# A change to a kernel

A Trainium2 kernel in raw Bass. Each change is traced through the code before it is run; then its result is given, and at the end why.

## The inputs

From the reference program:

~~~python
kernel_name = 'mk_flamingo_gated_d4_seqx_r8_6d53f1'
~~~

The reference program's inputs, by name, type and shape:

~~~text
x: float32 [16, 256, 128]
ctx_1024: float32 [16, 64, 128]
mask_Bx1xSxS2_ik1: int32 [16, 1, 256, 64]
g_xattn: float32 [4]
g_ffn: float32 [4]
L0_xattn_WQ: float32 [16, 128, 64]
L0_xattn_WK: float32 [16, 128, 64]
L0_xattn_WV: float32 [16, 128, 64]
L0_xattn_WO: float32 [1024, 128]
L0_ffn_weight: float32 [128, 128]
L0_ffn_bias: float32 [128]
L0_ffn_delta_w: float32 [128, 4]
L0_ffn_delta_act: float32 [1]
L1_xattn_Wv: float32 [8, 8]
L1_xattn_Wk: float32 [8, 8]
L1_xattn_Wq: float32 [8, 8]
L1_ffn_proj: float32 [128, 16]
L1_ffn_C1: float32 [16, 64]
L1_ffn_Win1: float32 [129, 64]
L1_ffn_Wout1: float32 [512, 64]
L1_ffn_C2: float32 [16, 64]
L1_ffn_Win2: float32 [513, 64]
L1_ffn_Wout2: float32 [128, 64]
L2_xattn_w_sim: float32 [384]
L2_xattn_b_sim: float32 [1]
L2_xattn_W_qv: float32 [512, 128]
L2_xattn_b_qv: float32 [128]
L2_ffn_input_ids: int32 [2, 64]
L2_ffn_gate_w: float32 [16, 128]
L2_ffn_gate_b: float32 [16]
L2_ffn_w13: float32 [16, 128, 128]
L2_ffn_w2: float32 [16, 128, 64]
L2_ffn_w13_s: float32 [128, 128]
L2_ffn_w2_s: float32 [128, 64]
L3_xattn_Wq: float32 [128, 128]
L3_xattn_bq: float32 [128]
L3_xattn_Wk: float32 [128, 128]
L3_xattn_bk: float32 [128]
L3_xattn_Wv: float32 [128, 128]
L3_xattn_bv: float32 [128]
L3_xattn_Wp: float32 [128, 128]
L3_xattn_bp: float32 [128]
L3_ffn_Wg: float32 [128, 8]
L3_ffn_W_in: float32 [8, 128, 512]
L3_ffn_W_out: float32 [8, 256, 128]
~~~

## The kernel

This version passes the check below. Parts that the changes do not touch are left out, as marked.

~~~python
import concourse.bass as bass
from concourse import mybir
from contextlib import ExitStack
class Steps:
    def __init__(self, eng, sem):
        self.eng, self.sem, self.n, self.base = eng, sem, 0, 0
    def __call__(self, ins):
        ins.then_inc(self.sem, 1)
        self.n += 1
        self.eng.wait_ge(self.sem, self.base + self.n)
    def loop(self, start, end, per, body):
        before = self.n
        with self.eng.Fori(start, end) as i:
# ... lines 14 to 17 left out
def flamingo_stack(nc, A, out):
    f32, bf16, i32, u32 = mybir.dt.float32, mybir.dt.bfloat16, mybir.dt.int32, mybir.dt.uint32
    ALU, ACT, AX = mybir.AluOpType, mybir.ActivationFunctionType, mybir.AxisListType
    MUL, ADD, SUB, MAX, MIN = ALU.mult, ALU.add, ALU.subtract, ALU.max, ALU.min
    ds = bass.ds
    B, S, D, T = 16, 256, 128, 64
    NT = B * S // 128
    H, HD = 16, D // 16
    TPG = 4
    NG = NT // TPG
    BPG = TPG * 128 // S
    GW = TPG * 128
    HT = H * T
# ... lines 31 to 34 left out
    NE3, F3, TOP3 = 8, 256, 2
    CAP3 = -(-TOP3 * B * S * 5 // (4 * NE3))
    ROUND = 1.5 * 2 ** 22
    ctx = ExitStack()
    with ctx:
# ... lines 40 to 48 left out
        big_a, big_b = sb("big_a", [128, B * HT]), sb("big_b", [128, B * HT])
# ... lines 50 to 54 left out
        xnT = sb("xnT", [128, 2, GW])
# ... lines 56 to 88 left out
        psum = ctx.enter_context(nc.psum_tensor("bank", [128, 8 * 512], f32))
        bank = [psum[:, 512 * i:512 * (i + 1)] for i in range(8)]
# ... lines 91 to 119 left out
        class Front:
            def __init__(self):
                self.xn, self.xT, self.xT_evac = sem("front_xn"), sem("front_xT"), sem("front_xT_evac")
                self.lg, self.lg_evac = sem("front_lg"), sem("front_lg_evac")
                self.lgT, self.lgT_evac = sem("front_lgT"), sem("front_lgT_evac")
        att_sems, narrow = Att(), Narrow()
        front_sems = Front()
# ... lines 127 to 132 left out
        ent_z, ent_root, ent_delta, ent_sqrt, routed = (sem("ent_z"), sem("ent_root"), sem("ent_delta"),
                                                       sem("ent_sqrt"), sem("routed"))
# ... lines 135 to 141 left out
        e = type("L2Experts", (), {name: sem(f"e_{name}") for name in (
            "c4", "cT", "cT_evac", "h", "silu", "act", "o", "o_read", "routed")})
        k3 = type("L3Experts", (), {name: sem(f"k_{name}") for name in (
            "h", "gelu", "act", "o", "acc", "p", "oh", "prefix", "max", "exp", "routed")})
        dma_w = [sem(f"dma_late{n}") for n in range(4)]
        COL_W1, COL_W3, COL_W2, COL_IN1, COL_IN2, COL_BQ, COL_BK, COL_BSIM = range(8)
        ROW_L0, ROW_QV, ROW_P = range(3)
        region = [NT * 128]
        def late(parts, *shape):
            n = 1
            for k in shape:
                n *= k
            start, region[0] = region[0], region[0] + n
            v = big_b[0:parts, start:start + n]
            names = " ".join("abc"[:len(shape)])
            return v.rearrange(f"p ({names}) -> p {names}", **dict(zip("abc", shape))) if len(shape) > 1 else v
        def scratch(store, at, parts, *shape):
            n = 1
            for k in shape:
                n *= k
            v = store[0:parts, at:at + n]
            names = " ".join("abc"[:len(shape)])
            return v.rearrange(f"p ({names}) -> p {names}", **dict(zip("abc", shape))) if len(shape) > 1 else v
        ctxN = scratch(big_a, 10240, T, B, D)
        xnT_all = big_b[:, 0:NT * 128]
        proj1, win1, wout1T = late(128, E1), late(128, 2, R1), late(128, 2, 128)
        win2, wout2T, cc = late(128, 4, R1), late(128, D), late(48, 2, R1)
        wqv = late(128, 4, D)
        gatewT, w13, w2T = late(128, NE2), late(128, 2, (NE2 + 2) * F2), late(128, NE2 // 2 + 1, D)
        wg3, w_in3, w_out3 = late(128, NE3), late(128, NE3, 2 * F3), late(128, 2 * NE3, D)
        late_loads = [[(proj1, A["proj1"]), (win2, A["win2"])],
                      [(wqv, A["wqv"]), (ctxN, A["ctxN"])],
                      [(gatewT, A["gatewT"]), (w13, A["w13"]), (w2T, A["w2T"])],
                      [(wg3, A["wg3"]), (w_in3, A["w_in3"]), (w_out3, A["w_out3"])]]
        for half in range(2):
            rows_h = slice(64 * half, 64 * half + 64)
            late_loads[0] += [(win1[:, half], A["win1"]), (wout2T[rows_h], A["wout2T"]),
                              (wout1T[rows_h], A["wout1T"].rearrange("r (u h d) -> r u h d", u=2, h=2)[:, :, half]),
                              (cc[0:E1, half], A["c1"]), (cc[32:32 + E1, half], A["c2"])]
        p4, p4T, prT = scratch(big_a, 0, 128, TPG, T), scratch(big_a, 512, T, GW), scratch(big_a, 1024, 128, GW)
        m1, rs4, wt, hc = (scratch(big_a, 1536, 128, NT), scratch(big_a, 1568, 128, 2, TPG), scratch(big_a, 1584, 128, 2, 2),
                           scratch(big_a, 1600, 128, 2))
        ew, mrow, wb = scratch(big_a, 1664, 2, S), scratch(big_a, 1920, 2, 4), scratch(big_a, 2048, 128, 2, D)
        u2, g2, rb = scratch(att, 0, T, B, D), scratch(att, 2048, 128, B * T), scratch(att, 3072, 1, B * T)
        mx8, ix8f = scratch(big_a, 4352, 128, NT, 8), scratch(big_a, 4864, 128, NT, 8)
        ix8 = big_a[:, 4608:4864].bitcast(u32).rearrange("p (t k) -> p t k", k=8)
        comb3 = att[:, 0:768].bitcast(bf16).rearrange("p (t k) -> p t k", t=NT)
        c4 = att[:, 768:1024].bitcast(bf16).rearrange("p (j k) -> p j k", j=TPG)
        cT = att[0:3 * NE2, 1024:1280].bitcast(bf16)
        sg, act2 = scratch(att, 1280, 128, 2, GW), scratch(att, 2304, 128, 2, GW)
        pr, idx2, val2 = scratch(big_a, 0, 128, NT, NE3), scratch(big_a, 768, 128, 2, NT), scratch(big_a, 832, 128, 2, NT)
        onehot_b = big_a[:, 896:1152].bitcast(bf16)
# ... lines 194 to 200 stand in the diff
        qT = att[:, 2 * HT + 512:2 * HT + 1024].rearrange("p (n s) -> p n s", n=2)
        oF = att[:, 2 * HT:2 * HT + 512].rearrange("p (c s) -> p c s", c=2)
        vz = vals[:, 0:4, :].rearrange("p a d -> p (a d)").rearrange("p (n k e) -> p n k e", n=2, k=8)
        keys_mid = att[:, 0:B * T]
        zs, z, ztmp, s1, s2, et1, et2, scan0 = (scratch(big_a, 512 * k, 128, NT, E1) for k in range(8))
        small = scratch(big_a, 4096, 128, 8, NT)
        a4, aT = scratch(big_a, 4352, 128, TPG, 128), scratch(big_a, 4864, 48, GW)
        g1s, g2s, z1s, z2s = (scratch(big_a, 5376 + 512 * k, 128, GW) for k in range(4))
        hT = scratch(big_a, 8192, 128, 4, GW)
        block = ctx.enter_context(nc.Block())
        w0 = big_b[:, 0:4 * 16 * 128].rearrange("p (w h d) -> p w h d", w=4, h=H)
        wqT, wkT, wvT, wo = (w0[0:64, k] for k in range(4))
        wqkT = big_b[:, 4 * 2048:5 * 2048].rearrange("p (h d) -> p h d", h=H)
        g0 = big_a[:, :].rearrange("p (b n) -> p b n", b=B)
        g1, g3 = (store[:, 0:B * HT // 2].rearrange("p (b n) -> p b n", b=B) for store in (big_b, big_a))
        @block.sync
        def _(sp):
            for dst, src in ((wkT, "wkT0"), (wqT, "wqT0")):
                sp.dma_start(dst, A[src]).then_inc(dma_wqk, 16)
            for dst, src in ((wvT, "wvT0"), (wo, "wo0")):
                sp.dma_start(dst, A[src]).then_inc(dma_wvo, 16)
            sp.dma_start(ctxT[:, :], A["ctxT"]).then_inc(dma_ctx, 16)
            for dst, src in ((head_of, "head_of"), (tg, "gates"), (ident, "ident"), (identb, "identb"), (spread3, "spread3"),
                             (tri, "tri"), (onesb, "onesb"), (causal, "causal")):
                sp.dma_start(dst[:, :], A[src]).then_inc(dma_const, 16)
            for half in range(2):
                sp.dma_start(negI[64 * half:64 * half + 64, :], A["negI"][:, 0:HT // 2]).then_inc(dma_const, 16)
            for r in range(4):
                for part in range(2):
                    at = 32 * r + 4 * part
                    sp.dma_start(sel[at:at + 4, :], A["spread3"][0:4, 0:4 * T]).then_inc(dma_const, 16)
            sp.dma_start(x[:, :, :], A["x"]).then_inc(dma_x, 16)
            sp.dma_start(wblk[:, :, :], A["blk1"]).then_inc(dma_blk, 16)
            for k, (dst, src) in enumerate(((deltas, "deltas"), (kconst, "kconst"), (rows, "rows"), (colb, "colb"),
                                            (gateb, "gateb"), (vbias3, "vbias3"), (wq0, "wq0"), (wp3, "wp3"))):
                sp.dma_start(dst[:], A[src]).then_inc(dma_late, 16)
            sp.dma_start(pbias3[:, :], A["rows"][:, ROW_P, :].broadcast_to([128, D])).then_inc(dma_bias, 16)
            sp.wait_ge(layer_done, 1)
            for half in range(2):
                sp.dma_start(mask_int[64 * half:64 * half + 64, :].rearrange("p (b s) -> p b s", b=B),
                             A["mask"]).then_inc(dma_mask, 16)
            sp.wait_ge(layer_done, 3)
            for n, loads in enumerate(late_loads):
                for dst, src in loads:
                    sp.dma_start(dst, src).then_inc(dma_w[n], 16)
            sp.dma_start(wblk[:, :, :], A["blk3"]).then_inc(dma_blk, 16)
            with sp.Fori(0, NG) as g:
                sp.wait_ge(k3.acc, NE3 * g + NE3)
                sp.dma_start(out[:, ds(TPG * g, TPG), :], x[:, ds(TPG * g, TPG), :]).then_inc(dma_out, 16)
            sp.wait_ge(dma_out, 16 * NG)
        @block.tensor
        def _(pe):
# ... lines 253 to 269 left out
            def attention0(s, G):
# ... lines 271 to 357 left out
                with pe.Fori(1, B - 2) as b:
# ... lines 359 to 505 left out
            def quantised_ffn():
# ... lines 507 to 527 left out
                with pe.Fori(1, NG - 1) as g:
                    turn(g)
                turn(NG - 1, last=True)
            def front(call, w, n_out):
                s = front_sems
# ... lines 533 to 538 left out
                def pair(u, first=False, last=False):
                    for q in range(2):
                        g = 2 * u + q
                        pe.wait_ge(s.xT_evac, NG * call + g + 1)
                        nc.tensor.matmul(bank[2 + q][0:n_out, :], w, xnT_all[:, ds(g * GW, GW)],
# ... lines 544 to 546 left out
                    for q in range(2):
                        ng = NG * call + 2 * u + q
                        pe.wait_ge(s.lgT_evac, ng + 1)
                        if not first:
                            pe.wait_ge(s.lg_evac, ng - 1)
# ... lines 552 to 558 left out
                with pe.Fori(1, NG // 2 - 1) as u:
                    pair(u)
                pair(NG // 2 - 1, last=True)
            def mumoe():
# ... lines 563 to 567 left out
                def rank1(g):
                    nc.tensor.matmul(bank[3][:, :], win1.rearrange("p k r -> p (k r)"), xnT_all[:, ds(g * GW, GW)],
# ... lines 570 to 618 left out
                with pe.Fori(2, NG - 1) as g:
# ... lines 620 to 718 left out
            def experts2():
# ... lines 720 to 726 left out
                def up(q, g, c, first=False):
                    r = (q * NC + c) % 2
                    if not (first and c < 2):
                        pe.wait_ge(e.act, NC * g + c - 1)
                    for k in range(2):
                        mm = nc.tensor.matmul(bank[3 * r + k][:, :], w13[:, k, c * 128:(c + 1) * 128],
                                              xnT_all[:, ds(g * GW, GW)], start=True, stop=True)
                    if c < NC - 1:
                        if c == 0:
                            pe.wait_ge(e.cT_evac, g + 1)
                        mm = nc.tensor.matmul(bank[3 * r + 2][:, :], spread3[:, c * 128:(c + 1) * 128], cT,
                                              start=True, stop=True)
                    mm.then_inc(e.h, 1)
                def down(q, g, c, first=False):
                    r, w = (q * NC + c) % 2, 128 if c < NC - 1 else F2
                    pe.wait_ge(e.act, NC * g + c + 1)
                    if c == 0 and not first:
                        pe.wait_ge(e.o_read, g)
                    for j in range(TPG):
                        mm = nc.tensor.matmul(bank[6][:, j * 128:(j + 1) * 128], act2[0:w, r, j * 128:(j + 1) * 128],
                                              w2T[0:w, c], start=(c == 0 and j == 0), stop=(c == NC - 1 and j == TPG - 1))
                    if c == NC - 1:
                        mm.then_inc(e.o, 1)
                def turn(q, g, first=False, last=False):
                    up(q, g, 0, first)
                    if not first:
                        down(1 - q, g - 1, NC - 1)
                    for c in range(1, NC):
                        up(q, g, c, first)
                        down(q, g, c - 1, first)
                        if c == NC - 2 and not last:
                            gate_transposes(g + 1)
                gate_transposes(0)
                turn(0, 0, first=True)
                turn(1, 1)
                with pe.Fori(1, NG // 2 - 1) as u:
                    turn(0, 2 * u)
                    turn(1, 2 * u + 1)
                turn(0, NG - 2)
                turn(1, NG - 1, last=True)
                down(1, NG - 1, NC - 1)
            def experts3():
                def prefix_sums():
                    pe.wait_ge(k3.oh, 1)
                    nc.tensor.matmul(bank[6][:, :], tri[:, :], onehot_b, start=True, stop=True)
                    nc.tensor.matmul(bank[7][:, :], onesb[:, :], onehot_b, start=True, stop=True).then_inc(k3.prefix, 1)
                def turn(g, first=False):
                    tokens = xnT_all[:, ds(g * GW, GW)]
                    def up(ex):
                        for f in range(2):
                            n = 2 * ex + f
                            r = n % 3
                            if n >= 3:
                                pe.wait_ge(k3.act, 2 * NE3 * g + n - 2)
                            elif not first:
                                pe.wait_ge(k3.act, 2 * NE3 * g - (0, 2, 1)[n])
                            for k in range(2):
                                c = k * F3 + f * 128
                                mm = nc.tensor.matmul(bank[2 * r + k][:, :], w_in3[:, ex, c:c + 128], tokens,
                                                      start=True, stop=True)
                            mm.then_inc(k3.h, 1)
                    def down(ex):
                        pe.wait_ge(k3.act, 2 * NE3 * g + 2 * ex + 2)
                        if not (first and ex < 2):
                            pe.wait_ge(k3.acc, NE3 * g + ex - 1)
# ... lines 792 to 807 stand in the diff
                with pe.Fori(1, NG) as g:
                    turn(g)
            fold_layer0()
            pe.wait_ge(dma_const, 18 * 16)
            pe.wait_ge(kernel0_evac, 8 + 2 * H)
            layer1_keys()
            pe.wait_ge(keys_evac, 4)
            attention0(att_sems, g0)
            pe.wait_ge(layer_done, 1)
            quantised_ffn()
            pe.wait_ge(layer_done, 2)
            pe.wait_ge(g_built, B)
            pe.wait_ge(mask_done, 1)
            narrow_attention(1, narrow, g1)
            pe.wait_ge(layer_done, 3)
            pe.wait_ge(dma_w[0], 12 * 16)
            front(0, proj1, E1)
            similarity_tables()
            mumoe()
            pe.wait_ge(layer_done, 4)
            similarity_attention()
            pe.wait_ge(layer_done, 5)
            pe.wait_ge(dma_blk, 32)
            layer3_keys()
            pe.wait_ge(dma_w[2], 3 * 16)
            pe.wait_ge(keys_evac, 6)
            front(1, gatewT, NE2)
            experts2()
            pe.wait_ge(layer_done, 6)
            pe.wait_ge(g_built, 2 * B)
            narrow_attention(3, narrow, g3)
            pe.wait_ge(layer_done, 7)
            pe.wait_ge(dma_w[3], 3 * 16)
            front(2, wg3, NE3)
            experts3()
        @block.scalar
        def _(act):
            step = Steps(act, act_step)
            def fold_weights():
                for n in range(0, 8, 2):
                    act.wait_ge(kernel0_mm, n + 1)
                    act.wait_ge(kernel0_evac, n)
                    src = bank[n][:, :]
                    if n < 4:
                        nc.scalar.copy(wqkT[:, 4 * n:4 * n + 4], src.rearrange("p (h d) -> p h d", h=4)).then_inc(kernel0_evac, 1)
                    else:
                        m = 2 * (n - 4)
                        for par in range(2):
                            cp = nc.scalar.copy(wvo[:, par, m:m + 2],
                                                src.rearrange("p (c q d) -> p c q d", c=2, q=2)[:, :, par])
                        cp.then_inc(kernel0_evac, 1)
            def layer0_keys():
                for n in range(0, 2 * H, 2):
                    act.wait_ge(kernel0_mm, 8 + n + 1)
                    act.wait_ge(kernel0_evac, 8 + n)
                    nc.scalar.copy(g0[:, 8 * (n % 2):8 * (n % 2) + 8, (n // 2) * T:(n // 2 + 1) * T],
                                   bank[n % 8][:, :].rearrange("p (b t) -> p b t", b=8)).then_inc(kernel0_evac, 1)
            def attention0(s):
                scale = 64 ** -0.5
                def feature_evac(b):
                    act.wait_ge(s.xT, b + 1)
                    nc.scalar.copy(xnT[:, 0, 0:S], bank[6][:, 0:S]).then_inc(s.xT_evac, 1)
                def maxima_evac(b):
                    act.wait_ge(s.nmT, b + 1)
                    nc.scalar.copy(nsplitT[:, :, :], bank[6][0:2 * H, 256:384].bitcast(bf16)
# ... lines 873 to 879 left out
                def evacuations(b, ahead=2):
                    nc.scalar.activation(warm[:, 0:1], tg[0:1, 0:1], ACT.Exp)
                    for r in range(2):
                        act.wait_ge(s.v, 2 * b + r + 1)
                        nc.scalar.copy(vals[:, 4 * r:4 * r + 4], bank[4 + r][:, :].rearrange("p (c d) -> p c d", c=4)) \
                            .then_inc(s.v_evac, 1)
                    for k in range(4):
# ... lines 887 to 889 left out
                        nc.scalar.copy(probsT[:, k // 2, (k % 2) * 512:(k % 2 + 1) * 512], bank[4 + k % 2][:, :]) \
# ... lines 891 to 900 left out
                with act.Fori(1, B - 2) as b:
# ... lines 902 to 906 left out
            def narrow_attention(L, s, scale):
                wide, t0 = L == 3, 0 if L == 1 else B
                def feature_evac(b):
                    act.wait_ge(s.xT, t0 + b + 1)
                    nc.scalar.copy(xnT[:, b % 2, 0:S], bank[6][:, 0:S]).then_inc(s.xT_evac, 1)
# ... lines 912 to 915 left out
                def maxima_evac(b):
                    act.wait_ge(s.nmT, t0 + b + 1)
                    nc.scalar.copy(msplitT[:, :], bank[4][:, 0:128].bitcast(bf16)).then_inc(s.nmT_evac, 1)
# ... lines 919 to 923 left out
                def output_evac(b):
                    act.wait_ge(s.o, t0 + b + 1)
                    nc.scalar.copy(oF.rearrange("p c s -> p (c s)"), bank[7]).then_inc(s.o_evac, 1)
                def turned_evac(b):
                    act.wait_ge(s.yT, b + 1)
                    nc.scalar.copy(xnT[:, 0, S:2 * S], bank[6][:, S:2 * S]).then_inc(s.yT_evac, 1)
# ... lines 930 to 947 left out
            def layer1_keys():
                for n in range(4):
                    act.wait_ge(keys_mm, n + 1)
                    nc.scalar.copy((keys_mid if n < 2 else khat)[:, (n % 2) * 512:(n % 2 + 1) * 512],
# ... lines 952 to 955 left out
            def quantised_ffn():
                act.wait_ge(wq_T, 1)
                nc.scalar.copy(wq0T[:, :], bank[2][:, 0:128]).then_inc(wq_evac, 1)
                with act.Fori(0, NG) as g:
                    act.wait_ge(q_xT, g + 1)
                    nc.scalar.copy(xnT[:, 0], bank[0][:, :]).then_inc(q_xT_evac, 1)
            def front(call, n_out):
                s = front_sems
                def features(u):
                    for q in range(2):
                        g = 2 * u + q
                        act.wait_ge(s.xT, NG * call + g + 1)
                        nc.scalar.copy(xnT_all[:, ds(g * GW, GW)], bank[q][:, :]).then_inc(s.xT_evac, 1)
                def pair(u, last=False):
                    for q in range(2):
                        act.wait_ge(s.lgT, NG * call + 2 * u + q + 1)
                        nc.scalar.copy(lgT[0:n_out, q], bank[2 + q][0:n_out, :]).then_inc(s.lgT_evac, 1)
                    if not last:
                        features(u + 1)
                    for q in range(2):
                        g = 2 * u + q
                        act.wait_ge(s.lg, NG * call + g + 1)
                        nc.scalar.copy(lg[:, ds(TPG * g, TPG), 0:n_out],
                                       bank[4 + q][:, 0:TPG * n_out].rearrange("p (j e) -> p j e", j=TPG)) \
                            .then_inc(s.lg_evac, 1)
                features(0)
                with act.Fori(0, NG // 2 - 1) as u:
                    pair(u)
                pair(NG // 2 - 1, last=True)
            def mumoe():
                def gate_evac(g):
                    act.wait_ge(r_aT, g + 1)
                    nc.scalar.copy(aT, bank[0][0:48, :]).then_inc(r_aT_evac, 1)
                def rank_gates(g, k):
                    act.wait_ge(r_g, g + 1)
                    nc.scalar.copy((g1s, g2s)[k], bank[1 + k][:, :]).then_inc(r_g_evac, 1)
# ... lines 992 to 999 left out
                def turn(g, first=False, last=False):
                    for c in range(4):
                        act.wait_ge(r_h, 2 * g + c // 2 + 1)
                        nc.scalar.activation(hT[:, c], bank[4 + c % 2][:, :], ACT.Gelu).then_inc(r_h_evac, 1)
# ... lines 1004 to 1013 left out
                gate_evac(0)
                rank_gates(0, 0)
                logit_roots(1)
                turn(0, first=True)
                turn(1)
                delta_roots(1)
                with act.Fori(2, NG - 1) as g:
                    turn(g)
                turn(NG - 1, last=True)
            def similarity_tables():
                for n in range(2):
                    act.wait_ge(m.rb, n + 1)
                    nc.scalar.activation(rb[:, n * 512:(n + 1) * 512], bank[6 + n][0:1, :], ACT.Identity,
                                         bias=colb[0:1, COL_BSIM:COL_BSIM + 1]).then_inc(m.rb_evac, 1)
                for n in range(4):
                    act.wait_ge(m.u, n + 1)
                    nc.scalar.copy(u2[:, 4 * n:4 * n + 4], bank[n][0:T, :].rearrange("p (b d) -> p b d", b=4)) \
                        .then_inc(m.u_evac, 1)
            def similarity_attention():
                def feature_evac(g):
                    act.wait_ge(m.xT, g + 1)
                    nc.scalar.copy(xnT[:, g % 2], bank[0][:, :]).then_inc(m.xT_evac, 1)
                feature_evac(0)
                for g in range(NG):
                    act.wait_ge(m.sub, g + 1)
                    nc.scalar.activation(p4, p4, ACT.Exp).then_inc(m.exp, 1)
                    act.wait_ge(m.peak, g + 1)
                    nc.scalar.activation(ew, bank[6][0:2, 0:S], ACT.Exp, bias=mrow[:, 0:1],
                                         accum_out=mrow[:, 1:2]).then_inc(m.ew, 1)
                    act.wait_ge(m.pT, g + 1)
                    nc.scalar.copy(p4T, bank[2][0:T, :]).then_inc(m.pT_evac, 1)
                    if g + 1 < NG:
                        feature_evac(g + 1)
            def experts2():
                NC = NE2 // 2 + 1
                def gate_evac(g):
                    act.wait_ge(e.cT, g + 1)
                    nc.scalar.copy(cT, bank[7][0:3 * NE2, 0:256].bitcast(bf16)).then_inc(e.cT_evac, 1)
                def turn(q, g, last=False):
                    for c in range(NC):
                        r, w = (q * NC + c) % 2, 128 if c < NC - 1 else F2
                        act.wait_ge(e.h, NC * g + c + 1)
                        nc.scalar.activation(sg[0:w, r], bank[3 * r][0:w, :], ACT.Silu).then_inc(e.silu, 1)
                        if c == NC - 2 and not last:
                            gate_evac(g + 1)
                gate_evac(0)
                with act.Fori(0, NG // 2 - 1) as u:
                    turn(0, 2 * u)
                    turn(1, 2 * u + 1)
# ... lines 1063 to 1069 stand in the diff
            def ln_roots(n):
                if n > 0:
                    nc.scalar.activation(warm[:, n:n + 1], ones[0:1, 0:1], ACT.Sqrt)
                act.wait_ge(ln_var, n + 1)
                nc.scalar.activation(rstd[:, :], lnt[:, 3], ACT.Sqrt).then_inc(ln_root, 1)
            fold_weights()
            act.wait_ge(dma_const, 18 * 16)
            nc.scalar.activation(tg[:, :], tg[:, :], ACT.Tanh).then_inc(gates_done, 1)
            act.wait_ge(dma_late, 8 * 16)
            exp2_deltas()
            layer0_keys()
            ln_roots(0)
            layer1_keys()
            attention0(att_sems)
            act.wait_ge(layer_done, 1)
            ln_roots(1)
            quantised_ffn()
            act.wait_ge(layer_done, 2)
            ln_roots(2)
            narrow_attention(1, narrow, D ** -0.5)
            act.wait_ge(layer_done, 3)
            ln_roots(3)
            front(0, E1)
            similarity_tables()
            mumoe()
            act.wait_ge(layer_done, 4)
            ln_roots(4)
            similarity_attention()
            act.wait_ge(layer_done, 5)
            ln_roots(5)
            for n in range(2):
                act.wait_ge(keys_mm, 4 + n + 1)
                nc.scalar.activation(khat[:, n * 512:(n + 1) * 512], bank[n][:, :], ACT.Identity,
                                     bias=colb[:, COL_BK:COL_BK + 1]).then_inc(keys_evac, 1)
            front(1, NE2)
            act.wait_ge(front_sems.lg_evac, 2 * NG)
            nc.scalar.activation(lg[:, :, :], lg[:, :, :], ACT.Sigmoid).then_inc(scores2_ready, 1)
            experts2()
            act.wait_ge(layer_done, 6)
            ln_roots(6)
            narrow_attention(3, narrow, HD ** -0.5)
            act.wait_ge(layer_done, 7)
            ln_roots(7)
            front(2, NE3)
            act.wait_ge(k3.max, 1)
            nc.scalar.activation(pr, pr, ACT.Exp).then_inc(k3.exp, 1)
            experts3()
        @block.gpsimd
        def _(pool):
            step = Steps(pool, pool_step)
            def spread_keys(G):
                with pool.Fori(0, B) as b:
# ... lines 1122 to 1138 left out
                                                ADD).then_inc(biased, 1)
            def quantised_ffn():
                with pool.Fori(0, NG) as g:
                    pool.wait_ge(q_rounded, g + 1)
                    blocks = [xn[:, k].rearrange("p j (n k) -> p (j n) k", k=32) for k in range(2)]
                    nc.gpsimd.tensor_tensor(blocks[1], blocks[0], qsc[:, 1, :].unsqueeze(2).broadcast_to([128, 16, 32]),
                                            MUL).then_inc(q_done, 1)
            def mumoe():
                def turn(g, first=False):
                    if not first:
                        pool.wait_ge(r_aT, g)
                    nc.gpsimd.tensor_copy(a4.rearrange("p j (k e) -> p j k e", k=4)[:, :, 0:2, 0:E1],
                                          zs[:, ds(TPG * g, TPG), :].unsqueeze(2).broadcast_to([128, TPG, 2, E1])) \
                        .then_inc(r_a4, 1)
                pool.wait_ge(routed, 1)
                step(nc.gpsimd.memset(a4, 0.0))
                turn(0, first=True)
                with pool.Fori(1, NG // 2) as g:
                    turn(g)
                pool.wait_ge(routed, 2)
                with pool.Fori(NG // 2, NG) as g:
                    turn(g)
            def similarity_keys():
                nc.gpsimd.tensor_scalar(g2, ctxT[:, :], colb[:, COL_W3:COL_W3 + 1], colb[:, COL_W1:COL_W1 + 1],
                                        MUL, ADD).then_inc(m.g2, 1)
            def similarity_norms():
                pool.wait_ge(stats_ready, 2)
                pool.wait_ge(m.xn, 1)
                for g in range(1, NG):
                    if g > 1:
                        pool.wait_ge(m.hc, g - 1)
                    for j in range(TPG):
                        t = TPG * g + j
                        ins = nc.gpsimd.tensor_scalar(xn[:, g % 2, j], x[:, t], mean[:, t:t + 1], rstd[:, t:t + 1], SUB, MUL)
                    ins.then_inc(m.xn, 1)
            def gate_copies():
                def turn(g, first=False):
                    if not first:
                        pool.wait_ge(e.cT, g)
                    nc.gpsimd.tensor_copy(c4[:, :, 0:3 * NE2], comb3[:, ds(TPG * g, TPG), :]).then_inc(e.c4, 1)
                    if first:
                        pool.wait_ge(keys_evac, 6)
                    for k in range(B // NG):
                        b = B // NG * g + k
                        nc.gpsimd.tensor_tensor(g3[:, b].rearrange("p (h t) -> p h t", h=H // 2) if first else
                                                g3[:, ds(b, 1), :].rearrange("p a (h t) -> p (a h) t", h=H // 2),
                                                khat[:, ds(b * T, T)].unsqueeze(1).broadcast_to([128, H // 2, T]),
                                                head8[:, :].unsqueeze(2).broadcast_to([128, H // 2, T]), MUL).then_inc(g_built, 1)
                step(nc.gpsimd.memset(c4, 0.0))
# ... lines 1188 to 1193 stand in the diff
            spread_keys(g1)
            quantised_ffn()
            pool.wait_ge(layer_done, 1)
            pool.wait_ge(dma_mask, 32)
            nc.gpsimd.tensor_scalar(notmask.rearrange("p b s -> p (b s)"), mask_int, 0, None, ALU.is_equal).then_inc(mask_done, 1)
            attention_norms(1, narrow)
            pool.wait_ge(layer_done, 3)
            similarity_keys()
            mumoe()
            similarity_norms()
            pool.wait_ge(e.routed, 1)
            gate_copies()
# ... lines 1206 to 1211 stand in the diff
            tensor_scalar, tensor_tensor, stt = (nc.vector.tensor_scalar, nc.vector.tensor_tensor,
                                                 nc.vector.scalar_tensor_tensor)
            step(nc.vector.memset(ones[:, :], 1.0))
            step(nc.vector.memset(msplit[:, :, :], 0.0))
            def fold_weights():
                for n in range(1, 8, 2):
                    dve.wait_ge(kernel0_mm, n + 1)
                    dve.wait_ge(kernel0_evac, n)
                    src = bank[n][:, :]
                    if n < 4:
                        nc.vector.tensor_copy(wqkT[:, 4 * n:4 * n + 4], src.rearrange("p (h d) -> p h d", h=4)).then_inc(kernel0_evac, 1)
                    else:
                        m = 2 * (n - 4)
                        for par in range(2):
                            cp = nc.vector.tensor_copy(wvo[:, par, m:m + 2],
                                                       src.rearrange("p (c q d) -> p c q d", c=2, q=2)[:, :, par])
                        cp.then_inc(kernel0_evac, 1)
            def layer0_keys():
                for n in range(1, 2 * H, 2):
                    dve.wait_ge(kernel0_mm, 8 + n + 1)
                    dve.wait_ge(kernel0_evac, 8 + n)
                    nc.vector.tensor_copy(g0[:, 8 * (n % 2):8 * (n % 2) + 8, (n // 2) * T:(n // 2 + 1) * T],
                                          bank[n % 8][:, :].rearrange("p (b t) -> p b t", b=8)).then_inc(kernel0_evac, 1)
                    if n == 1:
                        dve.wait_ge(dma_x, 16)
                    for t in (n - 1, n):
                        ins = nc.vector.bn_stats(stats[:, t], x[:, t])
                step(ins)
            def inverse_root(dst, v, root, r, t):
                step(nc.vector.reciprocal(r, root))
                step(tensor_tensor(t, r, r, MUL))
                step(stt(t, t, -0.5, v, MUL, MUL))
                step(stt(dst, t, 1.5, r, ADD, MUL))
            def ln_statistics(n):
                me, ve, mo, vo = (stats[:, :, k] for k in (1, 2, 4, 5))
                step(tensor_tensor(lnt[:, 0], me, mo, SUB))
                step(tensor_tensor(mean[:, :], me, mo, ADD))
                step(tensor_scalar(mean[:, :], mean[:, :], 0.5, None, MUL))
                step(tensor_tensor(lnt[:, 1], ve, vo, ADD))
                step(stt(lnt[:, 2], lnt[:, 0], 0.25, lnt[:, 0], MUL, MUL))
                step(stt(lnt[:, 3], lnt[:, 1], 1.0 / D, lnt[:, 2], MUL, ADD))
                tensor_scalar(lnt[:, 3], lnt[:, 3], LN_EPS, None, ADD).then_inc(ln_var, 1)
                dve.wait_ge(ln_root, n + 1)
                inverse_root(rstd[:, :], lnt[:, 3], rstd[:, :], lnt[:, 0], lnt[:, 1])
            def norm(dst, t):
                return tensor_scalar(dst, x[:, t], mean[:, ds(t, 1)], rstd[:, ds(t, 1)], SUB, MUL)
            def residual(n, t, o, out_read, count, tiles=1, statistics=True):
                view = x[:, ds(t, tiles), :].rearrange("p j d -> p (j d)")
                gate = tg[:, n // 2 + 4 * (n % 2):n // 2 + 4 * (n % 2) + 1]
# ... lines 1261 to 1430 left out
            def front(call):
                s = front_sems
# ... lines 1433 to 1442 left out
                with dve.Fori(1, NG // 2) as u:
                    pair(u)
                dve.wait_ge(s.lg_evac, NG * (call + 1))
            def wide(v, n=E1):
                return v.unsqueeze(2).broadcast_to([128, NT, n])
            class Entmax:
# ... lines 1449 to 1496 left out
                def gates(self):
# ... lines 1498 to 1507 left out
                    tt(o.zs, o.z, o.z, MUL).then_inc(routed, 1)
            def mumoe():
# ... lines 1510 to 1536 left out
                with dve.Fori(3, NG - 1) as g:
# ... lines 1538 to 1610 left out
            def route2():
# ... lines 1612 to 1628 left out
                ins.then_inc(e.routed, 1)
# ... lines 1630 to 1651 left out
                def pair(u, first=False):
                    turn(0, 2 * u, first)
                    turn(1, 2 * u + 1)
                pair(0, first=True)
                step.loop(1, NG // 2, 2 * (NC - 1), pair)
                output(NG - 1)
                token_statistics(TPG * (NG - 1), TPG)
            def route3():
                reduce = nc.vector.tensor_reduce
                wide8 = lambda v: v.unsqueeze(2).broadcast_to([128, NT, NE3])
                step(reduce(small3[:, 0], lg[:, :, 0:NE3], AX.X, MAX))
                tensor_tensor(pr, lg[:, :, 0:NE3], wide8(small3[:, 0]), SUB).then_inc(k3.max, 1)
                dve.wait_ge(k3.exp, 1)
                step(reduce(small3[:, 1], pr, AX.X, ADD))
                step(nc.vector.reciprocal(small3[:, 2], small3[:, 1]))
                step(tensor_tensor(pr, pr, wide8(small3[:, 2]), MUL))
                top8(pr)
                step(nc.vector.tensor_copy(idx2, ix8f.rearrange("p t k -> p k t")[:, 0:TOP3]))
                step(nc.vector.tensor_copy(val2, mx8.rearrange("p t k -> p k t")[:, 0:TOP3]))
                per_expert = [128, NE3, TOP3 * NT]
                flat = lambda v: v.rearrange("p k t -> p (k t)")
                step(tensor_tensor(onehot, flat(idx2).unsqueeze(1).broadcast_to(per_expert),
                                   kconst[:, 2, 0:NE3].unsqueeze(2).broadcast_to(per_expert), ALU.is_equal))
                nc.vector.tensor_copy(onehot_b, flat(onehot)).then_inc(k3.oh, 1)
                step(nc.vector.memset(restart, 1.0))
                step(nc.vector.memset(restart[:, :, 0:1], 0.0))
                dve.wait_ge(k3.prefix, 1)
                step(nc.vector.tensor_copy(flat(total), bank[7][:, :]))
                step(nc.vector.tensor_tensor_scan(flat(place), flat(restart), flat(total), 0.0, MUL, ADD))
                step(tensor_tensor(place, place, total, SUB))
                step(tensor_tensor(flat(place), flat(place), bank[6][:, :], ADD))
                step(stt(kept, place, float(CAP3), onehot, ALU.is_lt, MUL))
                step(tensor_tensor(gk, kept, flat(val2).unsqueeze(1).broadcast_to(per_expert), MUL))
                by_token = gk.rearrange("p e (k t) -> p e k t", k=TOP3)
                step(tensor_tensor(comb, by_token[:, :, 0], by_token[:, :, 1], ADD))
                step(reduce(small3[:, 3], comb.rearrange("p e t -> p t e"), AX.X, ADD))
                step(tensor_scalar(small3[:, 3], small3[:, 3], 1e-9, None, MAX))
                step(nc.vector.reciprocal(small3[:, 4], small3[:, 3]))
                step(stt(comb, comb, tg[:, 7:8], small3[:, 4].unsqueeze(1).broadcast_to([128, NE3, NT]), MUL, MUL))
                step.eng.drain().then_inc(k3.routed, 1)
            def experts3():
                def turn(g, first=False):
                    def add(ex):
                        dve.wait_ge(k3.o, NE3 * g + ex + 1)
                        if not (first and ex == 0):
                            dve.wait_ge(k3.acc, NE3 * g + ex)
                        for j in range(TPG):
                            t = x[:, ds(TPG * g + j, 1), :].rearrange("p a d -> p (a d)")
# ... lines 1700 to 1708 stand in the diff
                turn(0, first=True)
                with dve.Fori(1, NG) as g:
                    turn(g)
            fold_weights()
            dve.wait_ge(dma_const, 18 * 16)
            dve.wait_ge(dma_blk, 16)
            for k in range(3):
                w = wblk[:, k].rearrange("p (h d) -> p h d", h=H)
                ins = tensor_tensor(w, w, head_of[:, :].unsqueeze(2).broadcast_to([128, H, HD]), MUL)
            ins.then_inc(blk_ready, 1)
            step(tensor_tensor(head8[:, :], head_of[:, 0:H // 2], head_of[:, H // 2:H], ADD))
            quantised_weights()
            layer0_keys()
            dve.wait_ge(dma_late, 8 * 16)
            dve.wait_ge(gates_done, 1)
            ln_statistics(0)
            dve.wait_ge(kernel0_evac, 8 + 2 * H)
            dve.wait_ge(kernel0_mm, 8 + 2 * H)
            nc.vector.drain().then_inc(fold_used, 1)
            attention0(att_sems)
            nc.vector.drain().then_inc(layer_done, 1)
            dve.wait_ge(layer_done, 1)
            ln_statistics(1)
            quantised_ffn()
            nc.vector.drain().then_inc(layer_done, 1)
            dve.wait_ge(layer_done, 2)
            ln_statistics(2)
            nc.vector.drain().then_inc(stats_ready, 1)
            narrow_attention(1, narrow)
            nc.vector.drain().then_inc(layer_done, 1)
            dve.wait_ge(layer_done, 3)
            ln_statistics(3)
            front(0)
            mumoe()
            nc.vector.drain().then_inc(layer_done, 1)
            dve.wait_ge(layer_done, 4)
            ln_statistics(4)
            nc.vector.drain().then_inc(stats_ready, 1)
            similarity_attention()
            nc.vector.drain().then_inc(layer_done, 1)
            dve.wait_ge(layer_done, 5)
            ln_statistics(5)
            front(1)
            dve.wait_ge(scores2_ready, 1)
            route2()
            experts2()
            nc.vector.drain().then_inc(layer_done, 1)
            dve.wait_ge(layer_done, 6)
            ln_statistics(6)
# ... lines 1758 to 1823 left out
~~~

## The check

Each version is built for the chip and then run in the instruction-level simulator with its race detector on. The run must end, and the outputs must be finite and agree with the reference within bounds. A version can fail by a data race, a semaphore race, a deadlock, NaN or inf, wrong values, a read of memory that it has not written, or a refusal by the build. The simulator fills memory that was never written with NaN and refuses most reads of bytes that still belong to an earlier tile. The race detector takes semaphore waits and drains, with what follows from them, as order. Queue order serves between TensorE's matmuls and transposes, except in the row-tile case below; on another engine it does not order a compute instruction's write after an earlier compute instruction's read, whatever the distance. It also counts as data races, when nothing orders them, two engines on one PSUM bank and 32-partition quadrant, reads included; two matmuls from different row tiles of one tiling mode into one bank and quadrant; and two Pool instructions in which different Q7 cores both read or both write the same 16 partitions, the cores being counted from each operand's start partition. A wait on an engine's compute instruction covers its earlier compute instructions. Most reads of SBUF or PSUM bytes last written under another tensor's name are refused, padding included.

## Change 1, to the kernel above

~~~diff
--- before.py
+++ after.py
@@ -194,7 +194,7 @@
         onehot, restart, total, place, kept, gk = (scratch(big_a, 1152 + 512 * k, 128, NE3, 2 * NT) for k in range(6))
         comb = scratch(big_a, 5120, 128, NE3, NT)
         small3 = scratch(big_a, 5376, 128, 8, NT)
-        ga, hf = scratch(big_a, 6144, 128, 3, GW), scratch(big_a, 8192, 128, 4, GW)
+        ga, hf = scratch(big_a, 6144, 128, 3, GW), scratch(big_a, 8192, 128, 2 * NE3, GW)
         mask_int = big_a[:, 0:B * S].bitcast(i32)
         notmask = big_a[:, B * S:B * S * 3 // 2].bitcast(bf16).rearrange("p (b s) -> p b s", b=B)
         pT = att[:, 0:2 * HT].rearrange("p (i c s) -> p i c s", i=4, c=2)
@@ -792,16 +792,23 @@
                         for j in range(TPG):
                             for f in range(2):
                                 mm = nc.tensor.matmul(bank[6 + ex % 2][:, j * 128:(j + 1) * 128],
-                                                      hf[:, (2 * ex + f) % 4, j * 128:(j + 1) * 128],
+                                                      hf[:, 2 * ex + f, j * 128:(j + 1) * 128],
                                                       w_out3[:, 2 * ex + f], start=(f == 0), stop=(f == 1))
                         mm.then_inc(k3.o, 1)
+                    if first:
+                        for ex in range(NE3):
+                            if ex == 1:
+                                pe.wait_ge(front_sems.lg_evac, 3 * NG)
+                            up(ex)
+                            if ex == 3:
+                                prefix_sums()
+                        pe.wait_ge(k3.routed, 1)
+                        for ex in range(NE3):
+                            down(ex)
+                        return
                     up(0)
-                    if first:
-                        prefix_sums()
                     for ex in range(1, NE3):
                         up(ex)
-                        if first and ex == 1:
-                            pe.wait_ge(k3.routed, 1)
                         down(ex - 1)
                     down(NE3 - 1)
                 turn(0, first=True)
@@ -1063,7 +1070,11 @@
                 turn(0, NG - 2)
                 turn(1, NG - 1, last=True)
             def experts3():
-                with act.Fori(0, NG) as g:
+                for n in range(2 * NE3):
+                    act.wait_ge(k3.h, n + 1)
+                    nc.scalar.activation(ga[:, n % 3], bank[2 * (n % 3)][:, :], ACT.Gelu)
+                    nc.scalar.copy(hf[:, n], bank[2 * (n % 3) + 1][:, :]).then_inc(k3.gelu, 1)
+                with act.Fori(1, NG) as g:
                     for n in range(2 * NE3):
                         act.wait_ge(k3.h, 2 * NE3 * g + n + 1)
                         nc.scalar.activation(ga[:, n % 3], bank[2 * (n % 3)][:, :], ACT.Gelu).then_inc(k3.gelu, 1)
@@ -1188,6 +1199,10 @@
                 turn(0, first=True)
                 with pool.Fori(1, NG) as g:
                     turn(g)
+            def first_activations():
+                for n in range(2 * NE3):
+                    pool.wait_ge(k3.gelu, n + 1)
+                    nc.gpsimd.tensor_tensor(hf[:, n], hf[:, n], ga[:, n % 3], MUL).then_inc(k3.act, 1)
             pool.wait_ge(dma_const, 18 * 16)
             pool.wait_ge(fold_used, 1)
             pool.wait_ge(keys_evac, 4)
@@ -1206,6 +1221,7 @@
             pool.wait_ge(dma_bias, 16)
             step(nc.gpsimd.tensor_scalar(pbias3[:, :], pbias3[:, :], tg[:, 3:4], None, MUL))
             attention_norms(2, narrow)
+            first_activations()
         @block.vector
         def _(dve):
             step = Steps(dve, dve_step)
@@ -1700,9 +1716,13 @@
                             ins = stt(t, bank[6 + ex % 2][:, j * 128:(j + 1) * 128], comb[:, ex, ds(TPG * g + j, 1)], t,
                                       MUL, ADD)
                         ins.then_inc(k3.acc, 1)
+                    if first:
+                        for ex in range(NE3):
+                            add(ex)
+                        return
                     for n in range(2 * NE3):
                         dve.wait_ge(k3.gelu, 2 * NE3 * g + n + 1)
-                        tensor_tensor(hf[:, n % 4], ga[:, n % 3], bank[2 * (n % 3) + 1][:, :], MUL).then_inc(k3.act, 1)
+                        tensor_tensor(hf[:, n], ga[:, n % 3], bank[2 * (n % 3) + 1][:, :], MUL).then_inc(k3.act, 1)
                         if n % 2 and n > 1:
                             add(n // 2 - 1)
                     add(NE3 - 1)
~~~

### Trace

1. The diff, hunk by hunk.
 - `hf` grows from 4 to `2 * NE3` = 16 slots of GW columns at big_a column 8192.
 - PE `down` indexes `hf[:, 2 * ex + f]`. The first turn becomes: all `up`s, with a wait on `front_sems.lg_evac` before `up(1)`, `prefix_sums` after `up(3)`, a wait on `k3.routed`, then all `down`s.
 - ACT first trip: Gelu into `ga[:, n % 3]`, copy of the linear half into `hf[:, n]`, and `k3.gelu` on the copy. Its loop then starts at 1.
 - Pool gains `first_activations`: wait `k3.gelu`, `hf *= ga` in place, increment `k3.act`. It is called last on Pool.
 - DVE first turn only adds. Later turns write `hf[:, n]`.

2. Constants: NT = 4096/128 = 32, NG = 8, GW = 512, NE3 = 8. big_a has `B * HT` = 16·1024 = 16384 columns. `hf` needs 8192 + 16·512 = 16384, so it ends exactly at the edge. No new allocation is made.

3. Does the larger `hf` cover live data? `ga` is 6144..7680. The route3 scratch is `pr` from 0, six buffers ending at 4224, `mx8`/`ix8`/`ix8f` 4352..5120, `comb` to 5376 and `small3` to 5632. `g3` uses 8192 columns of big_a, 0..8191. `ctxN` is 10240..12287, used for layer 2, and `g0` is layer 0. ACT writes `hf` only after `act.wait_ge(layer_done, 7)`, which follows those layers. All of these are views of big_a, so no other tensor's name is involved.

4. PE first turn, banks. `up(0)`: n = 0 uses banks 0, 1; n = 1 uses banks 2, 3. Front's ACT reads of banks 0 and 1 precede `xT_evac`, which PE waits for on every group. Reads of banks 2 and 3 precede `lgT_evac`, waited likewise. These writes came straight after front before the change too.
 n = 2 uses banks 4, 5, which ACT evacuates into `lg`. Formerly `prefix_sums` stood in between with `k3.oh`. Is that order lost? The new `pe.wait_ge(front_sems.lg_evac, 3 * NG)` asks for 24: three calls of 8 increments each, so 24 is the final value and all evacuations are covered.

5. n ≥ 3 in trip 0: PE waits `k3.act >= n - 2`. At n = 3 that is 1, so Pool has finished index 0. Pool's increment 0 follows `k3.gelu >= 1`, carried by the copy. That wait covers the earlier Gelu on ACT as well, so both bank reads are over before banks 0, 1 are rewritten. At n = 15 PE waits for 13, meaning indices 0..12 are done, and index 12 was the last user of slot 0. This holds throughout.

6. `ga` reuse: ACT writes slot n % 3 after `k3.h >= n + 1`. That matmul followed PE's wait for Pool's index n − 3, the previous reader. The chain Pool, PE, ACT orders it. For n < 3 the region last belonged to `g3`, before layer_done 7.

7. Is Pool's operation legal? Its operands are `hf` and `ga`, both SBUF fp32 of [128, 512], starting at partition 0. The PSUM half was copied by ACT first, so Pool never touches PSUM, which the Trainium skill forbids it. In-place reading is element for element, each core on its own 16 partitions. Successive indices use separate `hf` slots, and since every operand starts at partition 0, no two cores meet on the same partitions.

8. Can the first turn stall? DVE gives `k3.max` after front, ACT does Exp and gives `k3.exp`, then enters `experts3`. PE meanwhile has issued n = 0..2 and holds at n = 3 until Pool's first product. ACT's Gelus need only `k3.h`, and Pool needs only `k3.gelu` once `attention_norms(2, narrow)` is over. DVE goes on to `k3.oh` without PE, then waits for `k3.prefix`. PE reaches that after n = 7, needing `k3.act` of 5, with nothing from DVE in that chain beyond `k3.max`. `up(4)`..`up(7)` end, DVE raises `k3.routed`, and the `down`s begin. No cycle.

9. Banks 6 and 7: `prefix_sums` writes them and DVE reads them before the drain that raises `k3.routed`. PE waits for it before `down(0)`. `down(2)` needs `k3.acc >= 1`, raised by `add(0)` after `k3.o >= 1`. The last, `down(7)`, needs `k3.act` 16 and `k3.acc` 6. DVE's `add(7)` needs `k3.o` 8 and `k3.acc` 7. Both ping-pong without a circular wait.

10. Two engines now raise `k3.act`: Pool 1..16, DVE from 17. Could a DVE increment satisfy a wait meant for Pool? DVE's first needs `k3.gelu >= 17`, hence `k3.h >= 17`, hence PE's `up(0)` at g = 1, whose wait is 16·1 − 0 = 16. PE had already waited for 16 in `down(7)` too. The increments are strictly ordered. `k3.gelu` stays ACT's alone: 16 in trip 0, then 17 onward, as DVE's `2 * NE3 * g + n + 1` expects.

11. Handover to g = 1. The `ga` slots: n = 0 reuses index 15's (act 16), n = 1 index 13's (act 14), n = 2 index 14's (act 15). These match `(0, 2, 1)[n]`, and the banks follow the same slots.
 `hf[:, n]` rewritten by DVE: the earlier readers are PE `down`s of g = 0, all covered since `add(7)` waited for `k3.o` 8. Pool's and ACT's writes precede those `down`s. A middle trip, g = 4: DVE has passed `k3.o` 32 before writing. In g = 7 `down(ex)` waits `k3.act` 112 + 2ex + 2, up to 128, all supplied.

12. DVE neighbours: `add(0)` in the first turn follows the drain after route3, and `comb` was finished under `step`. x tiles are updated again at `add(1)` only after `k3.acc >= 1`. The output DMA waits `8g + 8` of `k3.acc`, unchanged. The removed first-trip waits on `k3.gelu` by DVE guarded PSUM reads that DVE no longer makes.

13. Values: the product is gelu times the linear half, both fp32, with the copied half in place of the direct PSUM read. `hf` slots are written whole before any `down`. Nothing unwritten is read.

14. Weighing: no fault was met. The riskiest new access is `up(1)` writing banks 4 and 5 before routing is over, closed by `pe.wait_ge(front_sems.lg_evac, 3 * NG)`. Next is the shared `k3.act`, closed by the wait for 16 before g = 1. Bodies left out (front's DVE part, Pool's norms) are a small remaining doubt. The forecast is a pass.

Verdict before the run: it passes the check (chance of passing: 88 in 100).

### Result

The version passed the check.

## Why change 1 passed

A near version failed with a data race:

~~~text
PsumBankConflict: PSUM bank conflict (core 0): PE WRITE(bank) and the earlier Activation READ(bank) both use PSUM bank 4, partitions 0-31, and nothing orders them: the earlier instruction is Activation instruction #705 and engine PE is only synchronized with Activation instructions through #704.
Prior Instruction I-5681 : ACT TensorCopy wait:S[front_lg]>=23 out=[dt.float32@lg_set+384:[[512, 128], [16, 4], [1, 8]]] in=[dt.float32@bank_set+2048:[[4096, 128], [1, 32]]]  update:S[front_lg_evac]++1
[cut]
~~~

From that version to this one:

~~~diff
--- before.py
+++ after.py
@@ -798,4 +798,6 @@
                     if first:
                         for ex in range(NE3):
+                            if ex == 1:
+                                pe.wait_ge(front_sems.lg_evac, 3 * NG)
                             up(ex)
                             if ex == 3:
~~~

The weak place is the first turn's `up(1)`. For n = 2 it writes `bank[2 * r + k]` with r = 2, banks 4 and 5, and in the first turn neither branch of `up` waits there, since n < 3 and `first` is set. The last readers of those banks are ACT's copies of `bank[4 + q]` into `lg`, which raise `lg_evac`.

Before the change, `prefix_sums()` stood before `up(1)`. Its `pe.wait_ge(k3.oh, 1)` followed DVE's `dve.wait_ge(s.lg_evac, NG * (call + 1))`, which is 24, so the order was inherited. The change moves `prefix_sums()` after `up(3)` and puts `pe.wait_ge(front_sems.lg_evac, 3 * NG)`, also 24, before `up(1)`.

The near version lacks only that wait. Its message names ACT's copy waiting `front_lg` >= 23 (call 2, g = 6, q = 0) from bank 4 against a PE write. PE was ordered only through #704, likely the last `lgT_evac` copy. Bank 5, read for g = 7, was open likewise; the message does not name it.

The deciding rule is the checker's PSUM conflict rule, which the message applies. The Trainium skill's PSUM page agrees: two engines on one bank and quadrant must be kept apart, because the chip neither arbitrates nor stalls.

The trace in hindsight. The forecast was right. Step 4 decided it: it asked whether the order once carried by `k3.oh` was lost, and closed the question with `lg_evac` at 24, three calls of 8. The near run bears out that this wait is needed. Recounted and confirmed: `hf` ending at 16384, the waits 1 and 13 at n = 3 and 15, the handover values 16, 14 and 15, and `k3.o` 32 before g = 4. Step 14 admitted doubt over left-out bodies, front's DVE part and Pool's norms; the pass settles that doubt for the simulator.

To carry over. When a block is moved later on one engine, list what its semaphore wait ordered through other engines. Then check that each PSUM bank now written earlier is still ordered after the last read of that bank, by semaphore waits or drains and what follows from them.
